# A change to a kernel

A Trainium2 kernel in Tile. Each change is traced through the code before it is run; then its result is given, and at the end why.

## The inputs

The reference program's inputs, by name, type and shape:

~~~text
L0_attn_x: float32 [1, 2048, 512]
L0_attn_w_qkv: float32 [512, 1536]
L0_attn_w_out: float32 [512, 512]
L0_attn_q_gain: float32 [16]
L0_ffn_gate_w: float32 [512, 8]
L0_ffn_w_gate: float32 [8, 512, 352]
L0_ffn_w_up: float32 [8, 512, 352]
L0_ffn_w_down: float32 [8, 352, 512]
L0_ffn_sw_gate: float32 [512, 704]
L0_ffn_sw_up: float32 [512, 704]
L0_ffn_sw_down: float32 [704, 512]
~~~

## The kernel

This version passes the check below. Parts that the changes do not touch are left out, as marked.

~~~python
from contextlib import ExitStack
import numpy as np
import concourse.bass as bass
import concourse.tile as tile
from concourse import mybir
from concourse.masks import make_causal_mask, make_identity
from concourse._compat import with_exitstack
F32 = mybir.dt.float32
AF = mybir.ActivationFunctionType
ALU = mybir.AluOpType
AX = mybir.AxisListType
PSUM = bass.MemoryType.PSUM
P = 128
S = 2048
DM = 512
NH = 16
HD = 32
NC = DM // P
QB = 512
NB = S // QB
NT = S // P
TPB = QB // P
NE = 8
HE = 352
EPS_QK = 1e-6
EPS_LN = 1e-5
MASKED = -1e30
GAIN_MAX = 40.0
def rope_table():
    half = HD // 2
    inv_freq = np.float32(10000.0) ** (-np.arange(half, dtype=np.float32) / np.float32(half))
    theta = np.arange(S, dtype=np.float32)[:, None] * inv_freq[None, :]
# ... lines 33 to 39 stand in the diff
        tc.tile_pool(name="fconst", bufs=1) as fc,
        tc.tile_pool(name="f1", bufs=1) as f1,
        tc.tile_pool(name="f2", bufs=2) as f2,
        tc.tile_pool(name="f3", bufs=3) as f3,
        tc.tile_pool(name="fps_av", bufs=1, space=PSUM) as ps_av,
        ExitStack() as bank_pools,
    ):
        ones = fc.tile([P, 32], F32, name="ones")
        nc.gpsimd.memset(ones, 1.0)
        KV, Q, PR = 7, 4, 3
# ... lines 50 to 53 left out
        k_at = [carve(QB, TPB) for _ in range(KV)]
        v_at = [carve(QB, TPB) for _ in range(KV)]
        q_at = [carve(QB, 1)[:, 0, :] for _ in range(Q)]
        qk_at = [carve(2 * QB, TPB) for _ in range(2)]
        pr_at = [carve(4 * QB, 4) for _ in range(PR)]
# ... lines 59 to 61 left out
        def banks(phase, pairs, single):
            bank_pools.close()
            pools.clear()
            for kind, bufs in (("s", pairs), ("m", single)):
                if bufs:
                    pool = tc.tile_pool(name=f"fps_{kind}{phase}", bufs=bufs, space=PSUM)
                    pools[kind] = bank_pools.enter_context(pool)
        def psum(name):
            return pools["m"].tile([P, QB], F32, tag="m", name=name)
        due = {}
        now = [0]
        def later(k, what):
            due.setdefault(now[0] + k, []).append(what)
        def x_transposed(t):
            def step():
                pst = psum(f"fps_xT{t}")
                for c in range(NC):
                    nc.tensor.transpose(pst[:, c * P : (c + 1) * P], xs[t][:, c * P : (c + 1) * P], ident)
                nc.scalar.copy(xT[:, t, :], pst)
            return [step]
        def qkv(u, tl):
            g, b = divmod(u, NB)
            t = b * TPB + tl
            ps = []
            def part(cs):
                if not ps:
                    ps.append(psum(f"fps_qkv{u}_{tl}")[:, 0 : 3 * P].rearrange("p (s m) -> p s m", s=3))
                for c in cs:
                    nc.tensor.matmul(
                        ps[0],
# ... lines 92 to 96 left out
            def first():
                part((0, 1))
            def second():
                part((2, 3))
                nc.scalar.copy(qk_at[u % 2][:, tl, :].rearrange("p (s m) -> p s m", s=2), ps[0][:, 0:2, :])
                nc.scalar.copy(v_at[u % KV][:, tl, :], ps[0][:, 2, :])
                if tl == TPB - 1:
                    norm_rope(u)
            return [first, second]
        def norm_rope(u):
# ... lines 107 to 122 left out
            def lengths():
                nc.vector.tensor_reduce(rn, sq.rearrange("p (h d) -> p h d", d=HD), AX.X, ALU.add)
            seed = []
            def roots():
                seed.append(inv_sqrt_seed(nc, small, rn, EPS_QK, f"frn{u}"))
            def scale():
# ... lines 129 to 132 left out
            def rotate(i):
# ... lines 134 to 138 left out
                else:
                    nc.gpsimd.tensor_tensor(t1, tmp[:, 0], tmp[:, 1], ALU.subtract)
                    nc.vector.tensor_tensor(t2, tmp[:, 2], tmp[:, 3], ALU.add)
            steps = (squares, lengths, roots, scale, lambda: rotate(0), lambda: rotate(1))
            for what, k in zip(steps, (0, 0, 1, 1, 2, 2) if u < NB else (1, 2, 2, 3, 4, 5)):
                later(k, what)
            for s in range(2):
                shorts.append((now[0] + (3 if u < EARLY else 4 if u < NB else 7), qk_transposed(u, s), u))
        ready = set()
        EARLY = 2
        def qk_transposed(u, s):
            def step():
                psr = psum(f"fps_qkT{u}_{s}")
                for tl in range(TPB):
                    nc.tensor.transpose(
                        psr[:, tl * P : (tl + 1) * P], qk_at[u % 2][:, tl, s * P : (s + 1) * P], ident
                    )
                dst = q_at[u % Q] if s == 0 else k_at[u % KV].rearrange("p t m -> p (t m)")
                if s == 0 and u < EARLY:
                    nc.vector.tensor_copy(dst, psr)
                else:
                    nc.scalar.copy(dst, psr)
                ready.add((u, s))
            return step
# ... lines 163 to 166 left out
        def project(t):
            ps = []
            def part(gs):
                if not ps:
                    ps.append(psum(f"fps_o{t}"))
                for g in gs:
                    nc.tensor.matmul(
                        ps[0], xs[t][:, g * P : (g + 1) * P], wo_sb[:, g, :], start=(g == 0), stop=(g == NC - 1)
                    )
            def first():
                part((0, 1))
            def second():
                part((2, 3))
                r = res.pop(t)
                nc.vector.tensor_tensor(r, ps[0], r, ALU.add)
                stats = small.tile([P, 6], F32, tag="ln_stats", name=f"fstats{t}")
                nc.vector.bn_stats(stats, r)
                mv = small.tile([P, 2], F32, tag="ln_mv", name=f"fmv{t}")
                nc.vector.bn_aggr(mv, stats)
                seed = []
                last = now[0] + 1 >= NU
                def normed():
                    rstd = small.tile([P, 1], F32, tag="ln_rstd", name=f"frstd{t}")
                    if last:
                        inv_sqrt(nc, small, rstd, mv[:, 1:2], EPS_LN, f"fln{t}")
                    else:
                        inv_sqrt_step(nc, small, rstd, mv[:, 1:2], EPS_LN, seed[0], f"fln{t}")
                    nc.vector.tensor_scalar(xs[t], r, mv[:, 0:1], rstd, ALU.subtract, ALU.mult)
                    nc.sync.dma_start(x1d[t * P : (t + 1) * P, :], xs[t])
                    shorts.append((now[0] + (1 if last else 3), gate_transposed(t), None))
# ... lines 197 to 200 left out
                else:
                    later(1, lambda: seed.append(inv_sqrt_seed(nc, small, mv[:, 1:2], EPS_LN, f"fln{t}")))
                    later(2, normed)
            return [first, second]
        def gate_transposed(t):
            def step():
                psx = psum(f"fps_x1T{t}")
                for c in range(NC):
                    nc.tensor.transpose(psx[:, c * P : (c + 1) * P], xs[t][:, c * P : (c + 1) * P], ident)
                x1T = x1T_at[t]
                nc.scalar.copy(x1T, psx)
                x1T_done(t, x1T)
                if t % TPB == TPB - 1:
                    shorts.insert(0, (now[0] + 1, gates(t // TPB), None))
            return step
        def gates(b):
            def back(by_e):
                def step():
                    pl = psum(f"fps_logits{b}")[:, 0:P]
                    nc.tensor.transpose(pl, by_e, ident)
# ... lines 221 to 223 left out
                return step
            def step():
                pg = psum(f"fps_gate{b}")[:, 0:P]
# ... lines 227 to 238 left out
            return step
# ... lines 240 to 249 left out
        def scores(n):
# ... lines 251 to 253 left out
            pss[n] = [pools["s"].tile([P, 2, QB], F32, tag="s", name=f"fps_s{n}_{j}") for j in range(2)]
# ... lines 255 to 263 left out
        def exps(n, j):
            off = offset(n)
            nc.scalar.activation(
                pr_at[n % PR][:, 2 * j : 2 * j + 2, off:], pss[n][j][:, :, off:], AF.Exp, bias=neg_gmax
# ... lines 268 to 276 left out
        def sums(n):
# ... lines 278 to 282 left out
            if kt == 1:
                accs[g, b] = f2.tile([P, 4, QB], F32, tag="acc", name=f"facc{g}_{b}")
            shares = ((nc.vector, slice(0, 3)), (nc.gpsimd, slice(3, 4)))
            for eng, hs in shares if kt < b * TPB else ((nc.vector, slice(0, 4)),):
                acc = first = accs[g, b][:, hs, :]
                if kt == 1:
                    first = pr_at[(n - 1) % PR][:, hs, :]
                    if off:
                        eng.tensor_copy(acc[:, :, 0:off], first[:, :, 0:off])
                eng.tensor_tensor(acc[:, :, off:], first[:, :, off:], pr[:, hs, off:], ALU.add)
        def values(n):
# ... lines 294 to 296 left out
            if kt == 0:
                avs[g, b] = ps_av.tile([P, QB], F32, tag="av", name=f"fps_av{g}_{b}")
# ... lines 299 to 306 left out
            if kt == TPB * b + TPB - 1:
                y = f2.tile([P, QB], F32, tag="y", name=f"fy{g}_{b}")
                nc.scalar.copy(y, avs.pop((g, b)))
                ends.append((now[0] + 1, normalize(g, b, y)))
        def normalize(g, b, y):
            def step():
                pm = psum(f"fps_sum{g}_{b}")
# ... lines 314 to 317 left out
                den = accs.pop((g, b))[:, 3, :]
                rec = f1.tile([P, QB], F32, tag="rec", name=f"frec{g}_{b}")
# ... lines 320 to 325 left out
                nc.scalar.activation(rec, rec, AF.Exp, scale=-1.0)
                later(1, lambda: refine(rec, den))
            def refine(rec, den):
                nc.vector.tensor_tensor(den, den, rec, ALU.mult)
                nc.vector.scalar_tensor_tensor(rec, den, -2.0, rec, ALU.add, ALU.mult)
# ... lines 331 to 341 left out
            return step
        x1T_at = [x1T_kept[:, t * DM : (t + 1) * DM] for t in range(NT // 2)]
# ... lines 344 to 352 left out
        def long_step(n):
            if not queue or not may_start(queue[0][0], n):
                return False
            for step in queue.pop(0)[1]:
                step()
            if not read and (not queue or queue[0][0] is None):
                read.append(n)
                x_is_read()
            return True
        def short_step(n):
            for i, (at, step, u) in enumerate(shorts):
                if at <= n and (u is None or u < Q or n > last_of[u - Q]):
                    del shorts[i]
                    step()
                    return True
            return False
        def end_step(n):
            if ends and ends[0][0] <= n:
                ends.pop(0)[1]()
        def values_before(n):
            while pending and pending[0] < n:
                values(pending.pop(0))
        with tc.manual_schedule():
            tiles = [(u, tl) for u in range(NB) for tl in range(TPB)]
            def tile_step(i):
                if i > 0 and i + 2 < NT:
                    x_transposed(i + 2)[0]()
                for step in qkv(*tiles[i]):
                    step()
                if i == 0:
                    x_transposed(1)[0]()
# ... lines 384 to 389 stand in the diff
                for what in due.pop(now[0], []):
                    what()
                for _ in range(2):
                    short_step(now[0])
            for u in range(NB, NC * NB):
                for tl in range(TPB):
                    queue.append((u, qkv(u, tl)))
            fillers = more_pieces(psum, [mem[:, i * QB : i * QB + W] for i in (31, 32)])
            n = 0
            while n < NU or pending or queue or shorts or ends or due:
# ... lines 400 to 402 left out
                elif n == NU:
                    banks(2, 0, 7)
                if n < NU:
                    g, b, kt = units[n]
                    if kt == 0:
                        assert {(g * NB + b, 0)} <= ready, (n, g, b)
                    if kt == b * TPB:
                        assert {(g * NB + b, 1)} <= ready, (n, g, b)
# ... lines 411 to 413 left out
                    pending.append(n)
# ... lines 415 to 418 left out
                if n < NT - EARLY * TPB:
# ... lines 420 to 422 left out
                    for what in due.pop(n, []):
                        what()
                    short_step(n)
                elif n < NU:
# ... lines 427 to 434 left out
                    elif not long_step(n):
                        values_before(n)
                    for what in due.pop(n, []):
                        what()
                else:
                    long_step(n)
                    long_step(n)
                    values_before(n)
                    end_step(n)
                    for what in due.pop(n, []):
                        what()
                    if n - NU in (0, 5, 6, 7):
                        fillers.pop(0)()
                    short_step(n)
                    short_step(n)
# ... lines 450 to 456 stand in the diff
I32 = mybir.dt.int32
BF16 = mybir.dt.bfloat16
GW = 2 * NC * HE
DW = 3 * DM
DOWNS = NE * GW
def load_first(nc, dst, g_src, u_src):
    n = NC * HE
    nc.sync.dma_start(dst[:, 0:n].rearrange("p (c h) -> p c h", c=NC), g_src.rearrange("(c p) h -> p c h", p=P))
    nc.sync.dma_start(dst[:, n : 2 * n].rearrange("p (c h) -> p c h", c=NC), u_src.rearrange("(c p) h -> p c h", p=P))
def load_down(nc, dst, d_src):
    full = HE // P
    d = dst.rearrange("p (c m) -> p c m", c=3)
    nc.sync.dma_start(d[:, 0:full, :], d_src[0 : full * P, :].rearrange("(c p) m -> p c m", p=P))
    nc.sync.dma_start(d[0 : HE - full * P, full, :], d_src[full * P : HE, :])
def inv_sqrt(nc, pool, dst, src, eps, name):
    n = src.shape[-1]
    y = pool.tile([P, n], F32, tag=f"is_y{n}", name=f"{name}_y")
    w = pool.tile([P, n], F32, tag=f"is_w{n}", name=f"{name}_w")
    nc.vector.tensor_scalar(src, src, eps, None, ALU.add)
    nc.vector.tensor_scalar(y.bitcast(I32), src.bitcast(I32), -0.5, float(0x5F3759DF), ALU.mult, ALU.add)
    for i in range(3):
        nc.vector.tensor_tensor(w, src, y, ALU.mult)
        nc.vector.scalar_tensor_tensor(w, w, -0.5, y, ALU.mult, ALU.mult)
        nc.vector.scalar_tensor_tensor(dst if i == 2 else y, w, 1.5, y, ALU.add, ALU.mult)
def inv_sqrt_seed(nc, pool, src, eps, name):
    n = src.shape[-1]
    y = pool.tile([P, n], F32, tag=f"is_y{n}", name=f"{name}_y")
    nc.scalar.activation(y, src, AF.Ln, bias=eps)
    nc.scalar.activation(y, y, AF.Exp, scale=-0.5)
    return y
def inv_sqrt_step(nc, pool, dst, src, eps, y, name):
    n = src.shape[-1]
    w = pool.tile([P, n], F32, tag=f"is_w{n}", name=f"{name}_w")
    nc.vector.scalar_tensor_tensor(w, src, eps, y, ALU.add, ALU.mult)
    nc.vector.scalar_tensor_tensor(w, w, -0.5, y, ALU.mult, ALU.mult)
    nc.vector.scalar_tensor_tensor(dst, w, 1.5, y, ALU.add, ALU.mult)
def shared_parts(shared):
    full = 2 * HE // P * P
    cut = lambda lo, n, c: shared[:, lo : lo + n].rearrange("p (c h) -> p c h", c=c)
    n = NC * full
    return cut(0, n, NC), cut(n, n, NC), cut(2 * n, NC * P, NC), cut(2 * n + NC * P, (full // P + 1) * DM, full // P + 1)
def load_shared_expert(nc, shared, sw_gate, sw_up, sw_down):
    wg, wu, wm, wd = shared_parts(shared)
# ... lines 500 to 509 left out
CH = (2 * HE + P - 1) // P
BT = 2
W = BT * P
def hidden(a):
    return a.rearrange("p (c m) -> p c m", c=CH)
def shared_up_piece(nc, shared, x, hid, j, psum, act):
    wg, wu, wm, _ = shared_parts(shared)
    x = x.rearrange("p (t c m) -> p t c m", t=BT, c=NC)
    def product(tag, w, lo):
        ps = psum(tag)
        for c in range(NC):
            nc.tensor.matmul(
                ps.rearrange("p (t m) -> p t m", t=BT),
# ... lines 523 to 526 left out
            )
        return ps
    if j < CH - 1:
        pg = product("g", wg, j * P)
        nc.scalar.activation(act, pg, AF.Silu)
        pu = product("u", wu, j * P)
        nc.vector.tensor_tensor(hid[:, j, :], pu, act, ALU.mult)
    else:
        half = P // 2
        pm = product("u", wm, 0)
# ... lines 537 to 543 stand in the diff
        for t in range(NT):
            pst = ps_gl.tile([P, DM], F32, tag="x", name=f"ps_glT{t}")
            for c in range(NC):
                nc.tensor.transpose(pst[:, c * P : (c + 1) * P], xs[t][:, c * P : (c + 1) * P], ident)
            x1T = x1T_place(t)
            nc.scalar.copy(x1T, pst)
            x1T_done(t, x1T)
            pg = ps_gl.tile([P, NE], F32, tag="g", name=f"ps_gl{t}")
            for c in range(NC):
                nc.tensor.matmul(pg, x1T[:, c * P : (c + 1) * P], gw[:, c, 0:NE], start=(c == 0), stop=(c == NC - 1))
            nc.vector.tensor_copy(logits[:, t, :], pg)
def sparse_moe(tc, big, shared, xs, ident, logits, w_gate, w_up, w_down, x1d, x1Td, x1T_kept, yd, accd, out):
# ... lines 556 to 558 left out
    with (
        tc.tile_pool(name="mconst", bufs=1) as mc,
        tc.tile_pool(name="m1", bufs=1) as m1,
        tc.tile_pool(name="m2", bufs=2) as m2,
        tc.tile_pool(name="m4", bufs=4) as m4,
        tc.tile_pool(name="m5", bufs=5) as m5,
        tc.tile_pool(name="ps_x", bufs=1, space=PSUM) as ps_x,
        tc.tile_pool(name="ps_gu", bufs=2, space=PSUM) as ps_gu,
        tc.tile_pool(name="ps_h", bufs=1, space=PSUM) as ps_h,
        tc.tile_pool(name="ps_d", bufs=2, space=PSUM) as ps_d,
    ):
        ones = mc.tile([P, P], F32, name="mones")
        nc.gpsimd.memset(ones, 1.0)
        taken = [DOWNS + (NE - 4) * DW]
        def lent(n):
            taken[0] += n
            return big[:, taken[0] - n : taken[0]]
        hid_lent = [hidden(lent(CH * W)) for _ in range(2)]
        lent_early = lent(2 * P)
        last_down = big[:, DOWNS + (NE - 1) * DW :]
        at_tile_size = 2 * NT * NTILES
        before = last_down[:, at_tile_size : at_tile_size + P]
        nc.gpsimd.affine_select(before, ones, [[1, P]], ALU.is_gt, 0.0, base=0, channel_multiplier=-1)
# ... lines 582 to 589 left out
        nc.gpsimd.iota(places_i, [[1, P]], base=0, channel_multiplier=0)
        places = lent_early[:, 0:P]
        nc.vector.tensor_copy(places, places_i)
        row_i = m1.tile([P, 1], I32, name="row_i")
        nc.gpsimd.iota(row_i, [[0, 1]], base=0, channel_multiplier=1)
        row = mc.tile([P, 1], F32, name="row_number")
        nc.vector.tensor_copy(row, row_i)
        tile_no = places[:, 0:NT]
        at_place = big[:, (NE - 1) * GW :][:, 0 : NT * P].bitcast(BF16).rearrange("p (k t m) -> p k t m", k=2, t=NT)
        at_tile = last_down[:, 0:at_tile_size].bitcast(BF16)
# ... lines 600 to 613 stand in the diff
        def wide(a):
            return a.unsqueeze(2).to_broadcast([P, NT, NE])
        def reduced(src, op, name):
            r = mc.tile([P, NT], F32, name=name)
            nc.vector.tensor_reduce(r, src, AX.X, op)
            return r
        nc.vector.tensor_tensor(sc, logits, wide(reduced(logits, ALU.max, "lmax")), ALU.subtract)
        nc.scalar.activation(sc, sc, AF.Exp)
        rsum = mc.tile([P, NT], F32, name="rsum")
        nc.vector.reciprocal(rsum, reduced(sc, ALU.add, "lsum"))
        nc.vector.tensor_tensor(sc, sc, wide(rsum), ALU.mult)
        blank = m5.tile([P, DM], F32, tag="row", name="blank")
# ... lines 626 to 629 left out
        for k in range(2):
# ... lines 631 to 634 left out
            nc.vector.tensor_tensor(hot, rank, wide(reduced(hot, ALU.max, f"first{k}")), ALU.is_equal)
            if k == 0:
                nc.vector.scalar_tensor_tensor(sc, hot, -4.0, sc, ALU.mult, ALU.add)
            hots.append(hot)
            tops.append(top)
# ... lines 640 to 642 left out
        nc.vector.tensor_tensor(both, by_e[0], by_e[1], ALU.add)
# ... lines 644 to 654 left out
        slot, start = (lent(2 * NT).rearrange("p (k t) -> p k t", k=2) for _ in range(2))
        def place():
# ... lines 657 to 659 left out
            nc.vector.tensor_tensor_scan(
                upto_flat, chain.rearrange("p e t -> p (e t)"), tot, 0.0, ALU.mult, ALU.add
            )
            up_i = m1.tile([P, NE], I32, name="up_i")
            nc.vector.tensor_scalar(up_i, upto[:, :, NT - 1], float(P - 1), None, ALU.add)
            pos = upto
            nc.vector.tensor_tensor(upto_flat, pc[:, 0, :], upto_flat, ALU.add)
            nc.vector.tensor_tensor(upto_flat, upto_flat, tot, ALU.subtract)
# ... lines 668 to 672 left out
            nc.vector.tensor_tensor_scan(ends, ones[:, 0:NE], whole, 0.0, ALU.mult, ALU.add)
            first = m1.tile([P, NE], F32, name="first_slot")
            nc.vector.tensor_tensor(first, ends, whole, ALU.subtract)
            nc.vector.tensor_tensor(pos, pos, first.unsqueeze(2).to_broadcast([P, NE, NT]), ALU.add)
# ... lines 677 to 679 left out
            for k in range(2):
                mine = chain
                nc.vector.tensor_tensor(mine, pos, by_e[k], ALU.mult)
                nc.vector.tensor_reduce(slot[:, k, :], mine.rearrange("p e t -> p t e"), AX.X, ALU.add)
# ... lines 684 to 687 left out
            nc.vector.tensor_tensor(slot, slot, start, ALU.subtract)
            past = m5.tile([P, DM], F32, tag="row", name="past")[:, 0 : NTILES * (NE - 1)]
# ... lines 690 to 697 left out
            nc.vector.tensor_reduce(expert, past, AX.X, ALU.add)
            for k, width in enumerate((GW, DW)):
# ... lines 700 to 716 left out
        def locate():
# ... lines 718 to 729 left out
            nc.vector.tensor_tensor(rows_of, pl[:, 0:NTILES], tiles_of, ALU.add)
        def load_routed(kind, e):
            if kind == "gu":
                load_first(nc, big[:, e * GW : (e + 1) * GW], w_gate[e], w_up[e])
            else:
                load_down(nc, big[:, DOWNS + e * DW : DOWNS + (e + 1) * DW], w_down[e])
        HALF = NT // 2
        NBL = NT // BT
        wd = shared_parts(shared)[3]
        hids, held = {}, {}
        def block_of_x(b):
            if b < NBL // 2:
                a = x1T_kept[:, b * BT * DM : (b + 1) * BT * DM]
            else:
                n = b - NBL // 2
                a = spare[:, 0 : BT * DM] if n == 0 else big[:, (n - 1) * BT * DM : n * BT * DM]
            return a
        def read_block(b):
            n = b - NBL // 2
# ... lines 749 to 755 stand in the diff
                return hid_lent[b % 2]
            return hidden(big[:, (3 * BT * DM + b % 2 * CH * W) :][:, 0 : CH * W])
        def shared_up(b, j):
            name = f"s{b}_{j}"
            def psum(tag):
                return ps_gu.tile([P, W], F32, tag=tag, name=f"ps_{tag}{name}")
            act = m2.tile([P, HE], F32, tag="h", name=f"act{name}")[:, 0:W]
            shared_up_piece(nc, shared, block_of_x(b), hid_of(b), j, psum, act)
        def shared_down(b, done):
            hid = hid_of(b)
            pds = [ps_d.tile([P, DM], F32, tag="d", name=f"ps_ds{b * BT + tl}") for tl in range(BT)]
            for tl, pd in enumerate(pds):
                for j in range(CH - 1):
                    nc.tensor.matmul(
                        pd, hid[:, j, tl * P : (tl + 1) * P], wd[:, j, :], start=(j == 0), stop=False
                    )
            for tl, pd in enumerate(pds):
                rows = slice(tl * P // 2, (tl + 1) * P // 2)
                nc.tensor.matmul(
                    pd, hid[rows, CH - 1, tl * P : (tl + 1) * P], wd[rows, CH - 1, :], start=False, stop=True
                )
            for tl, pd in enumerate(pds):
                done(b * BT + tl, pd)
        DIRECT = 2 * BT
        def row_of(t):
            if t < DIRECT:
                held[t] = xs[t]
            else:
                held[t] = m5.tile([P, DM], F32, tag="row", name=f"x1_{t}")
                nc.sync.dma_start(held[t], x1d[t * P : (t + 1) * P, :])
        def first_done(t, pd):
            x1 = held.pop(t)
            acc = m5.tile([P, DM], F32, tag="row", name=f"acc{t}") if t < DIRECT else x1
            nc.vector.tensor_tensor(acc, pd, x1, ALU.add)
            nc.sync.dma_start(accd[t * P : (t + 1) * P, :], acc)
# ... lines 791 to 793 left out
            r = m5.tile([P, DM], F32, tag="row", name=f"rows{i}")
# ... lines 795 to 797 left out
        def transposed(i):
            src = fetched.pop(i)
            pst = ps_x.tile([P, NC, P], F32, tag="x", name=f"ps_xT{i}")
            for c in range(NC):
                nc.tensor.transpose(pst[:, c, :], src[:, c * P : (c + 1) * P], ident)
            xT = m2.tile([P, NC, P], F32, tag="xT", name=f"xT{i}")
            nc.any.tensor_copy(xT, pst)
            return xT
        def hidden_transposed(i, h):
            ph = ps_h.tile([P, NHC, P], F32, tag="h", name=f"ps_hT{i}")
            for c, w in enumerate(widths):
                nc.tensor.transpose(ph[:w, c, :], h[:, c * P : c * P + w], ident)
            hT = m2.tile([P, NHC, P], F32, tag="hT", name=f"hT{i}")
# ... lines 811 to 813 left out
        def down(i, hT, at_d):
            pd = ps_d.tile([P, DM], F32, tag="d", name=f"ps_dr{i}")
            for c, w in enumerate(widths):
                nc.tensor.matmul(
                    pd,
                    hT[:w, c, :],
                    big[:w, bass.ds(at_d + (DOWNS + c * DM), DM)],
                    start=(c == 0),
                    stop=(c == NHC - 1),
                )
# ... lines 824 to 838 stand in the diff
                row_of(t)
            for t in range(b * BT - HALF, (b + 1) * BT - HALF):
                held[t] = m5.tile([P, DM], F32, tag="row", name=f"old{t}")
                nc.sync.dma_start(held[t], accd[t * P : (t + 1) * P, :])
        def early_rows(t):
            with_experts(t, held[t])
# ... lines 845 to 855 stand in the diff
            downs = lambda *es: [("d", e) for e in es]
            loads = {
                (1, 0): gus(0, 1, 2),
                (1, 1): gus(4, 5),
                (1, 2): gus(6, 3),
                (2, 0): downs(0, 3, 5),
                (2, 4): gus(7) + downs(6, 7),
                (3, 0): downs(1, 4),
                (3, 5): downs(2),
            }
            for tl in range(BT):
# ... lines 867 to 873 stand in the diff
                            row_of(b * BT + tl)
                    for load in loads.get((b, j), ()):
                        load_routed(*load)
                    if (b, j) == (1, 3):
                        count()
                        place()
                    if (b, j) in ((1, 4), (2, 0)):
                        place_choice(b - 1)
                    if (b, j) == (2, 3):
# ... lines 883 to 886 left out
            shared_down(NBL // 2 - 1, first_done)
            read_block(NBL // 2)
            def routed(todo, first_xT):
                prev, xT = None, first_xT
                for i in todo:
                    if i + 3 in todo:
                        fetch(i + 3)
                    at_e, at_d = (
                        nc.tensor.value_load(table[0:1, k, i : i + 1], min_val=0, max_val=(NE - 1) * width)
                        for k, width in enumerate((GW, DW))
                    )
                    for kind, at in (("g", 0), ("u", NC * HE)):
                        ps = ps_gu.tile([P, HE], F32, tag=kind, name=f"ps_{kind}r{i}")
                        for c in range(NC):
                            nc.tensor.matmul(
                                ps,
                                xT[:, c, :],
                                big[:, bass.ds(at_e + (at + c * HE), HE)],
# ... lines 905 to 907 left out
                        if kind == "g":
                            h = m2.tile([P, HE], F32, tag="h", name=f"h{i}")
                            nc.scalar.activation(h, ps, AF.Silu)
# ... lines 911 to 914 left out
                        else:
                            nc.vector.tensor_tensor(h, ps, h, ALU.mult)
# ... lines 917 to 920 left out
                return prev
            prev = routed(range(USUAL), xT)
            shared_up(NBL // 2, 0)
            hT = hidden_transposed(prev[0], prev[1])
            down(prev[0], hT, prev[2])
        needed = nc.values_load(more, min_val=0, max_val=1, skip_runtime_bounds_check_because="it is a comparison")
        with tc.If(needed > 0), in_order():
            for i in range(USUAL, NTILES):
                fetch(i)
# ... lines 930 to 941 stand in the diff
                        shared_up(b, j)
                    if j == 0:
                        if b > NBL // 2:
                            shared_down(b - 1, second_done)
# ... lines 946 to 954 stand in the diff
        tc.tile_pool(name="aconst2", bufs=1) as ac,
        tc.tile_pool(name="pp", bufs=6) as pp,
        tc.tile_pool(name="ps_s", bufs=5, space=PSUM) as ps_s,
        tc.tile_pool(name="ps_av", bufs=1, space=PSUM) as ps_av,
        tc.tile_pool(name="ps_m", bufs=2, space=PSUM) as ps_m,
    ):
        mask = ac.tile([P, P], F32, name="mask")
        make_causal_mask(nc, mask, MASKED)
        kT, vn = ([
# ... lines 964 to 970 left out
        def qkv(t):
            b, tl = divmod(t, TPB)
            pst = ps_m.tile([P, QB], F32, tag="m", name=f"ps_xT{t}")
            for c in range(NC):
                nc.tensor.transpose(pst[:, c * P : (c + 1) * P], xs[t][:, c * P : (c + 1) * P], ident)
# ... lines 976 to 978 left out
            for s in range(3):
                psq = ps_m.tile([P, QB], F32, tag="m", name=f"ps_qkv{t}_{s}")
# ... lines 981 to 988 left out
                dst = qk[:, s * DM : (s + 1) * DM] if s < 2 else vn[b][:, tl, :]
                nc.scalar.copy(dst, psq)
# ... lines 991 to 993 left out
            nc.vector.tensor_reduce(rn, sq.rearrange("p (h d) -> p h d", d=HD), AX.X, ALU.add)
            nc.gpsimd.tensor_scalar(rn, rn, EPS_QK, None, ALU.add)
            nc.gpsimd.tensor_tensor(rn, rn, pow_mh, ALU.pow)
# ... lines 997 to 1011 left out
            nc.gpsimd.tensor_tensor(t1, tmp[:, 0], tmp[:, 1], ALU.subtract)
            nc.gpsimd.tensor_tensor(t2, tmp[:, 2], tmp[:, 3], ALU.add)
            qks[t] = qk
        def qk_transposed(t):
            b, tl = divmod(t, TPB)
            qk = qks.pop(t)
            qTs[t] = turn(6 * DM, 3, t, DM).rearrange("p (c m) -> p c m", c=NC)
            for s, dst in ((0, qTs[t]), (1, kT[b][:, :, tl * P : (tl + 1) * P])):
                psr = ps_m.tile([P, NC, P], F32, tag="m", name=f"ps_qkT{t}_{s}")
                for g in range(NC):
                    at = s * DM + g * P
                    nc.tensor.transpose(psr[:, g, :], qk[:, at : at + P], ident)
                nc.vector.tensor_copy(dst, psr)
        sums, yT, avs = {}, {}, {}
        def probabilities(t, g, i):
            b, tl = divmod(t, TPB)
            r = slice(32 * i, 32 * i + 32)
            if i == 0:
                sums[t, g] = small.tile([P, 4, NB], F32, tag="sums", name=f"sums{t}_{g}")
            mx = small.tile([P, NB], F32, tag="mx", name=f"mx{t}_{g}_{i}")
            st = []
            for j in range(b + 1):
                w = QB if j < b else (tl + 1) * P
                ps = ps_s.tile([P, QB], F32, tag="s", name=f"ps_s{t}_{g}_{i}_{j}")
                nc.tensor.matmul(
                    ps[:, :w], qTs[t][r, g, :], kT[j][r, g, :w], start=True, stop=(j < b)
                )
                if j == b:
                    nc.tensor.matmul(ps[:, w - P : w], ident, mask, start=False, stop=True)
                nc.vector.tensor_reduce(
                    mx[:, j : j + 1], ps[:, :w], AX.X, ALU.max, negate=(b == 0)
                )
                st.append((ps, w))
            negmax = mx[:, 0:1]
            if b > 0:
                nm = small.tile([P, 1], F32, tag="nm", name=f"nm{t}_{g}_{i}")
# ... lines 1048 to 1050 left out
            for j, (ps, w) in enumerate(st):
                e = pp.tile([P, QB], F32, tag="p", name=f"p{t}_{g}_{i}_{j}")
                nc.scalar.activation(
                    e[:, :w], ps[:, :w], AF.Exp, bias=negmax, accum_out=sums[t, g][:, i, j : j + 1]
                )
                pr.append((e, w))
            return t, g, i, pr
        def values(t, g, i, pr):
            b, tl = divmod(t, TPB)
            h = 4 * g + i
            if i == 0:
                avs[t, g] = ps_av.tile([P, P], F32, tag="av", name=f"ps_av{t}_{g}")
            av = avs[t, g]
            for j, (e, w) in enumerate(pr):
                pm = ps_m.tile([P, QB], F32, tag="m", name=f"ps_pT{t}_{g}_{i}_{j}")
                for at in range(0, w, P):
                    nc.tensor.transpose(pm[:, at : at + P], e[:, at : at + P], ident)
                pT = pp.tile([P, QB], F32, tag="pT", name=f"pT{t}_{g}_{i}_{j}")
# ... lines 1069 to 1081 left out
            sm = sums.pop((t, g))
            rec = small.tile([P, 4], F32, tag="rec", name=f"rec{t}_{g}")
            if b > 0:
                nc.vector.tensor_reduce(rec, sm[:, :, : b + 1], AX.X, ALU.add)
# ... lines 1086 to 1088 left out
            wide = small.tile([P, 4, HD], F32, tag="wide", name=f"wide{t}_{g}")
            nc.gpsimd.tensor_copy(wide, rec.unsqueeze(2).to_broadcast([P, 4, HD]))
            pm = ps_m.tile([P, QB], F32, tag="m", name=f"ps_rec{t}_{g}")
            nc.tensor.transpose(pm[:, 0:P], wide.rearrange("p h d -> p (h d)"), ident)
            recT = small.tile([P, P], F32, tag="recT", name=f"recT{t}_{g}")
            nc.any.tensor_copy(recT, pm[:, 0:P])
            nc.vector.tensor_tensor(yT[t][:, g, :], avs.pop((t, g)), recT, ALU.mult)
        def project(t):
            y = yT.pop(t)
# ... lines 1098 to 1100 left out
            nc.vector.tensor_tensor(xs[t], po, xs[t], ALU.add)
            layer_norm(xs[t], xs[t])
# ... lines 1103 to 1137 left out
    sw_down: bass.AP,
    rope: bass.AP,
    out: bass.AP,
):
    nc = tc.nc
    const = ctx.enter_context(tc.tile_pool(name="const", bufs=1))
    small = ctx.enter_context(tc.tile_pool(name="small", bufs=4))
    nc.scalar.preload_act_table_set("natural_log_exp_and_others")
    ident = const.tile([P, P], F32, name="ident")
# ... lines 1147 to 1152 stand in the diff
    taken = [NE * EW]
    def carve(n):
        taken[0] -= n
        return big[:, taken[0] : taken[0] + n]
    xa = carve(NT * DM).rearrange("p (t m) -> p t m", t=NT)
    xs = [xa[:, t, :] for t in range(NT)]
    dram = ctx.enter_context(tc.tile_pool(name="dram", bufs=1, space=bass.MemoryType.DRAM))
    x1d = dram.tile([S, DM], F32, name="x1d")
    x1Td = dram.tile([P, NT // 2 * DM], F32, name="x1Td")
    yd = dram.tile([NTILES * P, DM], F32, name="yd")
    accd = dram.tile([S // 2, DM], F32, name="accd")
    x1T_kept = big[:, DOWNS : DOWNS + NT // 2 * DM]
    def x1T_done(t, a):
        n = t - NT // 2
        if n >= 0:
            nc.sync.dma_start(x1Td[:, n * DM : (n + 1) * DM], a)
    def layer_norm(dst, src):
        stats = small.tile([P, 6], F32, tag="ln_stats", name="ln_stats")
        nc.vector.bn_stats(stats, src)
        mv = small.tile([P, 2], F32, tag="ln_mv", name="ln_mv")
        nc.vector.bn_aggr(mv, stats)
        rstd = small.tile([P, 1], F32, tag="ln_rstd", name="ln_rstd")
# ... lines 1175 to 1187 stand in the diff
        gain = ac.tile([P, NH], F32, name="gain")
        nc.sync.dma_start(gain, q_gain.partition_broadcast(P))
        wq_sb = [carve(3 * DM) for _ in range(NC)]
        def load_x(b):
            for t in range(b * TPB, (b + 1) * TPB):
                nc.sync.dma_start(xs[t], x[0, t * P : (t + 1) * P, :])
        def load_w(g, queues=(nc.sync,)):
            cols = slice(g * P, (g + 1) * P)
            for c in range(NC):
# ... lines 1197 to 1216 left out
        mem = big[:, 0 : taken[0]]
# ... lines 1218 to 1220 left out
        nc.vector.tensor_reduce(neg_gmax, gabs, AX.X, ALU.max, negate=True)
        small_gain = ac.tile([P, 1], F32, name="small_gain")
        nc.vector.tensor_scalar(small_gain, neg_gmax, -GAIN_MAX, None, ALU.is_ge)
        choice = ac.tile([P, 1], mybir.dt.int32, name="choice")
        nc.vector.tensor_copy(choice, small_gain)
        bounded = nc.values_load(
            choice[0:1, 0:1], min_val=0, max_val=1, skip_runtime_bounds_check_because="it is a comparison"
        )
        with tc.If(bounded > 0) as branch:
# ... lines 1230 to 1236 stand in the diff
            load_shared()
            def x1T_place(t):
                n = t if t < NT // 2 else t % 4
# ... lines 1240 to 1246 stand in the diff
                    piece()
    sparse_moe(tc, big, shared, xs, ident, logits, w_gate, w_up, w_down, x1d, x1Td, x1T_kept, yd, accd, out)
_INS = [
    "L0_attn_x",
    "L0_attn_w_qkv",
    "L0_attn_w_out",
    "L0_attn_q_gain",
    "L0_ffn_gate_w",
    "L0_ffn_w_gate",
# ... lines 1256 to 1262 left out
def kernel(**inputs):
# ... lines 1264 to 1272 left out
    for name, a in given.items():
        arrays[f"in_{name}_dram"] = a
        args.append(
            nc.dram_tensor(f"in_{name}_dram", a.shape, _mybir.dt.from_np(a.dtype), kind="ExternalInput").ap()
        )
    for i, (shape, dtype) in enumerate(_OUTS):
        dt = _mybir.dt.from_np(_np.dtype(dtype))
        args.append(nc.dram_tensor(f"out_{i}_dram", shape, dt, kind="ExternalOutput").ap())
# ... lines 1281 to 1285 left out
~~~

## The check

Each version is built for the chip and then run in the instruction-level simulator with its race detector on. The run must end, and the outputs must be finite and agree with the reference within bounds. A version can fail by a data race, a semaphore race, a deadlock, NaN or inf, wrong values, a read of memory that it has not written, or a refusal by the build. The simulator fills memory that was never written with NaN and refuses most reads of bytes that still belong to an earlier tile. Tile gives a tile its slot at its first write; tiles of one tag take their slots in the order in which the code first writes them, while other ready work may be reordered; a deadlock over slots is found when the kernel is built. The race detector takes semaphore waits and drains, with what follows from them, as order. Queue order serves between TensorE's matmuls and transposes, except in the row-tile case below; on another engine it does not order a compute instruction's write after an earlier compute instruction's read, whatever the distance. It also counts as data races, when nothing orders them, two engines on one PSUM bank and 32-partition quadrant, reads included; two matmuls from different row tiles of one tiling mode into one bank and quadrant; and two Pool instructions in which different Q7 cores both read or both write the same 16 partitions, the cores being counted from each operand's start partition. A wait on an engine's compute instruction covers its earlier compute instructions. Most reads of SBUF or PSUM bytes last written under another tensor's name are refused, padding included.

## Change 1, to the kernel above

~~~diff
--- before.py
+++ after.py
@@ -33,7 +33,7 @@
     return np.concatenate([np.cos(theta), np.sin(theta)], axis=1).astype(np.float32)
 def fast_attention(
     tc, mem, xT, xa, x, x1d, wq_sb, wo_sb, gain, rope_sb, gw, logits, ident, neg_gmax, small, x_is_read,
-    x1T_kept, x1T_done, more_pieces,
+    x1T_kept, x1T_done, more_pieces, keep_busy,
 ):
     nc = tc.nc
     with (
@@ -384,6 +384,7 @@
                     x_transposed(2)[0]()
             banks(0, 2, 3)
             x_transposed(0)[0]()
+            keep_busy(psum("fps_busy"), 6)
             for i in range(EARLY * TPB):
                 now[0] = i - EARLY * TPB
                 tile_step(i)
@@ -450,7 +451,8 @@
                     if n - NU in (1, 2):
                         fillers.pop(0)()
                 n += 1
-            assert not fillers
+            while fillers:
+                fillers.pop(0)()
 EW = 2 * NC * HE + 3 * DM
 NTILES = (2 * S + NE * (P - 1)) // P
 USUAL = 2 * S // P + NE // 2
@@ -537,7 +539,7 @@
         nc.scalar.activation(act[half:, :], pm[:half, :], AF.Silu)
         nc.vector.tensor_tensor(hid[0:half, j, 0:P], pm[half:, 0:P], act[half:, 0:P], ALU.mult)
         nc.vector.tensor_tensor(hid[half:, j, P:], pm[half:, P:], act[half:, P:], ALU.mult)
-HID0 = 5 * GW
+HIDS = 5 * GW, DOWNS + 5 * DW
 def gate_logits(tc, xs, gw, logits, ident, x1T_place, x1T_done):
     nc = tc.nc
     with tc.tile_pool(name="ps_gl", bufs=2, space=PSUM) as ps_gl:
@@ -600,14 +602,6 @@
         at_tile = at_tile.rearrange("p (k t d i) -> p k t d i", k=2, t=NT, d=2)
         rows_of = mc.tile([P, NTILES], I32, name="rows_of")
         spare = m1.tile([P, CH * W], F32, name="spare")
-        def layer_norm(dst, src, name):
-            stats = m2.tile([P, 6], F32, tag="ln_stats", name=f"stats{name}")
-            nc.vector.bn_stats(stats, src)
-            mv = m2.tile([P, 2], F32, tag="ln_mv", name=f"mv{name}")
-            nc.vector.bn_aggr(mv, stats)
-            rstd = m2.tile([P, 1], F32, tag="ln_rstd", name=f"rstd{name}")
-            inv_sqrt(nc, m2, rstd, mv[:, 1:2], EPS_LN, f"ln{name}")
-            nc.vector.tensor_scalar(dst, src, mv[:, 0:1], rstd, ALU.subtract, ALU.mult)
         def by_expert(name):
             return lent(NT * NE).rearrange("p (t e) -> p t e", t=NT)
         sc = by_expert("sc")
@@ -749,7 +743,7 @@
             nc.sync.dma_start(block_of_x(b), x1Td[:, n * BT * DM : (n + 1) * BT * DM])
         def hid_of(b):
             if b == 0:
-                return hidden(big[:, HID0 : HID0 + CH * W])
+                return hidden(big[:, HIDS[0] : HIDS[0] + CH * W])
             if b == NBL // 2 - 1:
                 return hidden(spare[:, :])
             if b < NBL // 2:
@@ -824,15 +818,32 @@
             y = m4.tile([P, DM], F32, tag="y", name=f"y{i}")
             nc.any.tensor_copy(y, pd)
             nc.sync.dma_start(yd[i * P : (i + 1) * P, :], y)
-        def with_experts(t, acc):
+        brought = {}
+        def bring(t):
             for k in range(2):
                 y = m4.tile([P, DM], F32, tag="y", name=f"y{k}_{t}")
                 nc.gpsimd.indirect_dma_start(
                     y, None, yd, bass.IndirectOffsetOnAxis(ap=slot_i[:, k, t : t + 1], axis=0)
                 )
+                brought[t, k] = y
+        def with_experts(t, acc):
+            for k in range(2):
+                y = brought.pop((t, k))
                 nc.vector.scalar_tensor_tensor(acc, y, tops[k][:, t : t + 1], acc, ALU.mult, ALU.add)
-        def finish(t, acc):
-            layer_norm(acc, acc, t)
+        norm_at = big[:, 3 * GW : 3 * GW + 5 * NT].rearrange("p (i t) -> p i t", i=5)
+        norms = lambda i, t, n=1: norm_at[:, i, t : t + n]
+        scalings = []
+        def statistics(t, acc):
+            stats = m2.tile([P, 6], F32, tag="ln_stats", name=f"stats{t}")
+            nc.vector.bn_stats(stats, acc)
+            nc.vector.bn_aggr(norm_at[:, 0:2, t], stats)
+        def roots(t, n):
+            nc.gpsimd.tensor_scalar(norms(2, t, n), norms(1, t, n), EPS_LN, None, ALU.add)
+            nc.gpsimd.tensor_tensor(norms(2, t, n), norms(2, t, n), norms(4, t, n), ALU.pow)
+            nc.gpsimd.tensor_tensor(norms(3, t, n), norms(0, t, n), norms(2, t, n), ALU.mult)
+            nc.gpsimd.tensor_scalar(norms(3, t, n), norms(3, t, n), -1.0, None, ALU.mult)
+        def scaled(t, acc):
+            nc.scalar.activation(acc, acc, AF.Identity, bias=norms(3, t), scale=norms(2, t))
             nc.sync.dma_start(out[0, t * P : (t + 1) * P, :], acc)
         def read_rows(b):
             for t in range(b * BT, (b + 1) * BT):
@@ -845,11 +856,29 @@
         def old_rows(t):
             acc = held.pop(t)
             with_experts(t, acc)
-            finish(t, acc)
+            statistics(t, acc)
+            roots(t, 1)
+            scalings.append((step[0] + 1, lambda: scaled(t, acc)))
         def second_done(t, pd):
             acc = held.pop(t)
             nc.vector.tensor_tensor(acc, pd, acc, ALU.add)
-            finish(t, acc)
+            statistics(t, acc)
+            if t % BT == BT - 1:
+                roots(t - 1, 2)
+            scalings.append((step[0] + 1, lambda: scaled(t, acc)))
+        def last_done(t, pd):
+            acc = held.pop(t)
+            nc.vector.tensor_tensor(acc, pd, acc, ALU.add)
+            statistics(t, acc)
+            scalings.append(acc)
+            if t < NT - 1:
+                return
+            roots(t - 1, 2)
+            one, two = scalings
+            nc.scalar.activation(one, one, AF.Identity, bias=norms(3, t - 1), scale=norms(2, t - 1))
+            nc.scalar.dma_start(out[0, (t - 1) * P : t * P, :], one)
+            nc.vector.tensor_scalar(two, two, norms(0, t), norms(2, t), ALU.subtract, ALU.mult)
+            nc.sync.dma_start(out[0, t * P : (t + 1) * P, :], two)
         in_order = lambda: tc.manual_schedule(engines={mybir.EngineType.PE, mybir.EngineType.SP})
         with in_order():
             gus = lambda *es: [("gu", e) for e in es]
@@ -867,7 +896,8 @@
                 row_of(tl)
             for b in range(1, NBL // 2):
                 for j in range(CH):
-                    shared_up(b, j)
+                    if (b, j) != (1, 0):
+                        shared_up(b, j)
                     if j == 0:
                         shared_down(b - 1, first_done)
                         for tl in range(BT):
@@ -930,12 +960,15 @@
             last = routed(range(USUAL, NTILES), transposed(USUAL))
             hT = hidden_transposed(last[0], last[1])
             down(last[0], hT, last[2])
-        with in_order():
+        ET = mybir.EngineType
+        step = [0]
+        with tc.manual_schedule(engines={ET.PE, ET.SP, ET.DVE, ET.Pool, ET.Activation}):
+            nc.gpsimd.memset(norm_at[:, 4, :], -0.5)
             work = {}
             for b in range(NBL // 2, NBL):
                 first = b * BT
-                work[b] = [lambda t=first + k: early_rows(t) for k in range(BT)]
-                work[b] += [lambda t=first - HALF + k: old_rows(t) for k in range(BT)]
+                work[b] = [(early_rows, first + k) for k in range(BT)]
+                work[b] += [(old_rows, first - HALF + k) for k in range(BT)]
             for b in range(NBL // 2, NBL):
                 for j in range(CH):
                     if (b, j) != (NBL // 2, 0):
@@ -946,9 +979,17 @@
                         read_rows(b)
                         if b + 1 < NBL:
                             read_block(b + 1)
-                    elif work[b]:
-                        work[b].pop(0)()
-            shared_down(NBL - 1, second_done)
+                    while scalings and scalings[0][0] <= step[0]:
+                        scalings.pop(0)[1]()
+                    if j >= 2:
+                        add, t = work[b][j - 2]
+                        add(t)
+                    if j < len(work[b]):
+                        bring(work[b][j][1])
+                    step[0] += 1
+            while scalings:
+                scalings.pop(0)[1]()
+            shared_down(NBL - 1, last_done)
 def general_attention(tc, mem, more, x1d, xs, wq_sb, wo_sb, gain, rope_sb, ident, pow_mh, layer_norm, small):
     nc = tc.nc
     with (
@@ -1147,6 +1188,11 @@
     make_identity(nc, ident)
     pow_mh = const.tile([P, 32], F32, name="pow_mh")
     nc.gpsimd.memset(pow_mh, -0.5)
+    def keep_busy(ps, n):
+        for _ in range(n):
+            nc.tensor.matmul(ps[:, 0:P], ident, ident, start=True, stop=True)
+    with tc.tile_pool(name="ps_busy", bufs=1, space=PSUM) as ps_busy:
+        keep_busy(ps_busy.tile([P, P], F32, name="busy"), 16)
     big = const.tile([P, NE * EW], F32, name="big")
     shared = const.tile([P, 2 * EW], F32, name="shared")
     logits = const.tile([P, NT, NE], F32, name="logits")
@@ -1175,13 +1221,14 @@
         nc.gpsimd.tensor_scalar(rstd, mv[:, 1:2], EPS_LN, None, ALU.add)
         nc.gpsimd.tensor_tensor(rstd, rstd, pow_mh[:, 0:1], ALU.pow)
         nc.vector.tensor_scalar(dst, src, mv[:, 0:1], rstd, ALU.subtract, ALU.mult)
-    def first_block(psum, acts):
-        def piece(j):
+    def first_pieces(psum, acts):
+        def piece(b, j):
             return lambda: shared_up_piece(
-                nc, shared, x1T_kept[:, 0 : BT * DM], hidden(big[:, HID0 : HID0 + CH * W]), j,
-                lambda tag: psum(f"ps_{tag}s0_{j}")[:, 0:W], acts[j % 2],
+                nc, shared, x1T_kept[:, b * BT * DM : (b + 1) * BT * DM],
+                hidden(big[:, HIDS[b] : HIDS[b] + CH * W]), j,
+                lambda tag: psum(f"ps_{tag}s{b}_{j}")[:, 0:W], acts[j % 2],
             )
-        return [piece(j) for j in range(CH)]
+        return [piece(0, j) for j in range(CH)] + [piece(1, 0)]
     def load_shared():
         load_shared_expert(nc, shared, sw_gate, sw_up, sw_down)
     with tc.tile_pool(name="aconst", bufs=1) as ac, tc.tile_pool(name="asmall", bufs=3) as asmall:
@@ -1230,7 +1277,7 @@
             xT = shared[:, 0 : NT * DM].rearrange("p (t m) -> p t m", t=NT)
             fast_attention(
                 tc, mem, xT, xa, x, x1d, wq_sb, wo_sb, gain, rope_sb, gw, logits, ident, neg_gmax, asmall, load_shared,
-                x1T_kept, x1T_done, first_block,
+                x1T_kept, x1T_done, first_pieces, keep_busy,
             )
         with branch.Else():
             general_attention(tc, mem, shared, x1d, xs, wq_sb, wo_sb, gain, rope_sb, ident, pow_mh, layer_norm, asmall)
@@ -1240,7 +1287,7 @@
                 return (x1T_kept if t < NT // 2 else mem)[:, n * DM : (n + 1) * DM]
             gate_logits(tc, xs, gw, logits, ident, x1T_place, x1T_done)
             with tc.tile_pool(name="ps_first", bufs=4, space=PSUM) as ps_first:
-                for piece in first_block(
+                for piece in first_pieces(
                     lambda name: ps_first.tile([P, QB], F32, tag="f", name=name),
                     [mem[:, i * QB : i * QB + W] for i in (31, 32)],
                 ):
~~~

### Trace

1. The diff in order.
   - `fast_attention` takes `keep_busy` and runs six matmuls into one "m" PSUM tile.
   - The filler assert becomes a loop that runs what is left.
   - `HID0` becomes `HIDS`, with a second place at `DOWNS + 5 * DW`.
   - The MoE `layer_norm` goes. `bring`, `statistics`, `roots` and `scaled` arrive, with `norm_at` in `big` at `3 * GW`.
   - `old_rows` and `second_done` defer their scaling through `scalings`. `last_done` is new.
   - `shared_up(1, 0)` is skipped, its work moving to the attention phase.
   - The last phase is manually ordered on five engines, with `step` and a new work rhythm.
   - Sixteen warm-up matmuls go into pool `ps_busy`. `first_pieces` gives seven pieces.

2. `keep_busy`. `ident` is made before either call, and each matmul has `start=True`, with an output of 128 fp32 columns, inside one bank. `banks(0, 2, 3)` takes 4 + 3 banks and `fps_av` one, so 8 of 8. The busy tile is one more "m" turn, last touched by its own sixth matmul, so its release needs nothing later. `ps_busy` closes before the other PSUM pools open. This closes.

3. Does `HIDS[1]` hit live data? `GW` = 2*4*352 = 2816, `DOWNS` = 22528, `DW` = 1536. `HIDS[1]` = 30208, and `CH * W` = 6*256 = 1536, so the range is 30208..31744. `xa` begins at 34816 - 8192 = 26624, so the range is `xs[7]` to `xs[9]`. The piece runs after the main loop, when `shorts` is empty and every transposition and x1d store is already written in the code. Tile orders the overwrite after those reads. Later only `xs[0..3]` are used directly (`DIRECT` = 4).

4. Does the reader use that place? `lent` starts at `DOWNS + 4 * DW` = 28672, so `hid_lent[1]` is 30208..31744, and `hid_of(1)` returns it. Both branches of the If run `piece(1, 0)`. Its input, columns 1024..2048 of `x1T_kept`, holds tiles 2 and 3. The name is `big` throughout. `load_down` of expert 5 comes at (2, 0), after `shared_down(1)`. Skipping `shared_up(1, 0)` is sound.

5. Fillers: seven pieces, six popped at `n - NU` in 0, 1, 2, 5, 6, 7, and the rest by the new loop inside the same manual block, with `pools["m"]` still open. This holds.

6. `norm_at` is columns 8448..8528. In the last phase x blocks use 0..3072 and hiddens 3072..6144, so nothing overlaps. `norm_at[:, 4, :]` gets -0.5 from the memset before `roots` reads it. `bn_aggr` writes rows 0 and 1 before `roots` reads them, row 2 gets (var + eps)^-0.5, and row 3 gets -mean * rstd. Identity with that scale and bias gives the normalised row. All operands are fp32 in SBUF starting at partition 0, legal on Pool, ScalarE and VectorE.

7. Tag "y" has 4 buffers. j=0 brings 2 tiles, j=1 makes 4, j=2 adds the first row (frees 2) then brings 2, and j=3 does the same. The peak is 4 with each release ahead in the code. The tag fits.

8. Tag "row" has 5 buffers (`m5`, bufs=5). Who holds them at block boundaries? In `read_rows(b)`, `row_of` takes two tiles for t >= 8, and the "old" loop takes two more. At b=4 that is row8, row9, old0 and old1, four of five.

9. Tracing b=4, with `step` 0 to 5. `work[4]` is early 8, early 9, old 0, old 1. `old_rows(0)` runs at j=4 (step 4), appending its scaling for step 5. At j=5 that scaling runs, with its `nc.sync.dma_start(out...)`, so old0 ends. Then `old_rows(1)` appends a scaling for step 6.

10. b=5, j=0, step 6. `shared_down(4, second_done)` finishes rows 8 and 9 and appends their scalings for step 7; nothing stores them yet. Before the change `finish` issued the store at once. Next, still under `if j == 0:`, comes `read_rows(5)`. Only after that does `while scalings and scalings[0][0] <= step[0]` scale old1, and rows 8 and 9 wait until j=1.

11. Live tiles when `read_rows(5)` begins are row8, row9 and old1, three. Four new ones are first written: row10 and row11 take the two free slots, and old2 needs a sixth. Its first write is `nc.sync.dma_start(held[t], accd[...])` on SP.

12. Could a release come first by reordering? The block is `tc.manual_schedule` with `ET.SP` among its engines, so SP keeps written order. Each candidate's last access is the store in `scaled`, also `nc.sync.dma_start`, later on SP than the blocked load. ScalarE scaling could run, but the store is behind the load. Load waits for slot, slot waits for store, store waits for load: a cycle, independent of timing. The `popped` entries of `held` free nothing, since the lambdas still access the tiles.

13. Remaining place: `last_done` gets an emptied `scalings`, collects accs 14 and 15, and calls `roots(14, 2)` after both statistics. Its values would be right.

14. The weights of experts, the hidden places, the norm arithmetic and the PSUM counts all close. The one fault is the "row" tag: six or more tiles are demanded of five slots, with the releasing stores queued behind the load on SP. It is met on every schedule at b=5, and such a slot deadlock is found while the kernel is built. The forecast is a deadlock.

Verdict before the run: it deadlocks (chance of passing: 4 in 100).

### Result

The version deadlocked.

~~~text
DeadlockException: Deadlock detected!
Tile old2_19704 (needed by I-19705, InstDMACopy from kernel.py::853) is waiting for a slot of tag 'row' of pool 'm5' (bufs=5); all of that tag's slots are held by old1_19541, x1_10_19700, x1_11_19702, x1_8_19535, x1_9_19537.
If the tiles on a line above must be live at the same time, raise bufs= for their tag or give some of them another tag.
  line 1328, in kernel: with _tile.TileContext(nc) as tc:
~~~

## Trying a fix

Steps 10 to 12 found this. `x1_10` and `x1_11` hold the two free slots; `old1`, `x1_8` and `x1_9` await deferred stores, so `old2` finds none of `bufs=5`. `read_rows(b)` is put behind all three stores, hence moves behind the scalings of `j == 1`, keeping deferral and buffers.

~~~diff
--- before.py
+++ after.py
@@ -977,9 +977,10 @@
                         if b > NBL // 2:
                             shared_down(b - 1, second_done)
-                        read_rows(b)
                         if b + 1 < NBL:
                             read_block(b + 1)
                     while scalings and scalings[0][0] <= step[0]:
                         scalings.pop(0)[1]()
+                    if j == 1:
+                        read_rows(b)
                     if j >= 2:
                         add, t = work[b][j - 2]
~~~

At `j == 0` the last old row is stored, at `j == 1` both rows of the previous block; only then are four rows loaded into five slots, and the first `held[t]` is used at `j == 2`. Every release then precedes its request on SP. The added SBUF is zero. What remains is a fault that the build stopped before reaching, in the new norm arithmetic or the moved filler piece; steps 3 to 6 argue against one. Chance of passing: 85 in 100.

The patched version passed the check.

The run confirms that five slots suffice once the loads follow the due stores, and that the rest of the change passes with them; the patched version was not run on a chip. The patch cures the fault. All four row loads of a block move from `j == 0` to `j == 1`, one step nearer to the first use at `j == 2`.

## Why change 1 failed

A tile's request for a slot must not stand ahead, on a queue that keeps its written order, of the access whose completion releases that slot. The rule comes from the stated check and the message. Before the change, `finish` issued each store inside `old_rows` and `second_done`, so every old holder's last access stood ahead of the next `read_rows`.

On a chip. The build stops while the instructions are being ordered, so no program exists and nothing reaches a chip.

The trace in hindsight. Steps 8 to 12 decided it and hold: the build stopped at the tile and for the holders that they count. Step 3's claim that Tile orders the overwrite of `xs[7]` to `xs[9]` after their reads rests on the builder. It is supported, with steps 2, 4, 5, 6, 7 and 13, by the pass of the patched version, which keeps those lines; no run tested any of them alone. The trace named no second fault, and none showed.

To carry over. When a change defers a tile's last access or moves a first write earlier, recount the live tiles of its tag at each new first write in written order, across the block boundary, and check that on a manually ordered queue enough releasing accesses come before the first writes that need the slots.
